# A change to a kernel

A Trainium2 kernel in raw Bass. Each change is traced through the code before it is run; then its result is given, and at the end why.

## The inputs

From the reference program:

~~~python
kernel_name = 'mk_adaln_d1_jaxref_r8_3ce4e8'
_drawn_inputs = setup_inputs
def setup_inputs(seed: int=0):
    np.random.seed(seed)
    _w = jnp.asarray
    def _L0_attn_setup():
        import jax, jax.numpy as jnp
        import numpy as np
        B, S, D = (4, 256, 128)
        H = 16
        HD = D // H
        key = jax.random.key(seed)
        ks = jax.random.split(key, 5)
        x = jax.random.normal(ks[0], (B, S, D), dtype=jnp.float32)
        w_qkv = jax.random.normal(ks[1], (3 * D, D), dtype=jnp.float32) * (1.0 / np.sqrt(D))
        b_qkv = jax.random.normal(ks[2], (3 * D,), dtype=jnp.float32) * 0.01
        w_out = jax.random.normal(ks[3], (D, D), dtype=jnp.float32) * (1.0 / np.sqrt(D))
        b_out = jax.random.normal(ks[4], (D,), dtype=jnp.float32) * 0.01
        return {'x': x, 'w_qkv': w_qkv, 'b_qkv': b_qkv, 'w_out': w_out, 'b_out': b_out}
    _L0_attn_in = _L0_attn_setup()
    def _L0_ffn_setup():
        import jax, jax.numpy as jnp
        import numpy as np
        import math
        DMODEL = 128
        DFF = 512
        NUM_EXPERTS = 8
        TOPK = 2
        CAP_FACTOR = 1.25
        EPS = 1.1920929e-07
        def _trunc_normal(key, shape, fan_in, scale=1.0):
            std = scale * (1.0 / fan_in) ** 0.5
            return jax.random.truncated_normal(key, -2.0, 2.0, shape, jnp.float32) * std
        key = jax.random.key(seed)
        ks = jax.random.split(key, 5)
        return {'x': jax.random.normal(ks[0], (2, 256, DMODEL), jnp.float32), 'router_weight': _trunc_normal(ks[1], (NUM_EXPERTS, DMODEL), DMODEL), 'ff_pre_act_weight': _trunc_normal(ks[2], (NUM_EXPERTS, DFF, DMODEL), DMODEL), 'gate_weight': _trunc_normal(ks[3], (NUM_EXPERTS, DFF, DMODEL), DMODEL), 'ff_post_act_weight': _trunc_normal(ks[4], (NUM_EXPERTS, DMODEL, DFF), DFF)}
    _L0_ffn_in = _L0_ffn_setup()
    _L0_c = _w((lambda *s: np.random.randn(*s).astype(np.float32) * 0.05)(4, 128))
    _L0_wmod = _w((lambda *s: np.random.randn(*s).astype(np.float32) * 0.05)(128, 6 * 128) * 128 ** (-0.5))
    _d = {'L0_attn_x': _L0_attn_in['x'], 'L0_attn_w_qkv': _L0_attn_in['w_qkv'], 'L0_attn_b_qkv': _L0_attn_in['b_qkv'], 'L0_attn_w_out': _L0_attn_in['w_out'], 'L0_attn_b_out': _L0_attn_in['b_out'], 'L0_ffn_router_weight': _L0_ffn_in['router_weight'], 'L0_ffn_ff_pre_act_weight': _L0_ffn_in['ff_pre_act_weight'], 'L0_ffn_gate_weight': _L0_ffn_in['gate_weight'], 'L0_ffn_ff_post_act_weight': _L0_ffn_in['ff_post_act_weight'], 'L0_c': _L0_c, 'L0_wmod': _L0_wmod}
    _x0 = _d['L0_attn_x']
    _d['L0_attn_x'] = jax.random.normal(jax.random.fold_in(jax.random.key(seed), 1), (4, 1024, 128), dtype=_x0.dtype)
    del _x0
    return _d
def setup_inputs(seed=0):
    import zlib
    import numpy as np
    out = dict(_drawn_inputs(seed))
    spreads = {}
    factors = {'L0_attn_b_qkv': 8.0, 'L0_attn_b_out': 8.0}
    for name, (base, spread) in spreads.items():
        noise = np.random.default_rng([zlib.crc32(name.encode()), seed]).standard_normal(out[name].shape)
        drawn = base * np.exp(spread * noise) if base else spread * noise
        out[name] = jnp.asarray(drawn.astype(out[name].dtype))
    for name, factor in factors.items():
        out[name] = (out[name] * factor).astype(out[name].dtype)
    return out
~~~

## The kernel

This version passes the check below. Parts that the changes do not touch are left out, as marked.

~~~python
from contextlib import ExitStack
import concourse.bass as bass
from concourse import mybir
ALU = mybir.AluOpType
ACT = mybir.ActivationFunctionType
F32 = mybir.dt.float32
BF16 = mybir.dt.bfloat16
F32R = mybir.dt.float32r
I32 = mybir.dt.int32
AX = mybir.AxisListType
P = 128
NB, S, D = 4, 1024, 128
H, HD = 16, 8
GH = 4
NG = H // GH
NN = NB * NG
T = NB * S
NT = T // P
BT = S // P
NE, F = 8, 512
CAP = 1280
SLOTS = NE * CAP
# ... lines 23 to 25 left out
ROW = D + 2
# ... lines 27 to 30 left out
SCALE = float(HD) ** -0.5
QUNITS = [
# ... lines 33 to 43 left out
KUNITS = [
# ... lines 45 to 50 left out
    [(3, 1, 0, 512, 0)],
    [(4, 1, 0, 512, 0)],
    [(5, 1, 128, 384, 0), (7, 1, 384, 128, 384)],
# ... lines 54 to 60 stand in the diff
    kb, qc, q0, w, col = piece
    return kb * P == qc * 512 + q0
MASKED = [any(diagonal(p) for p in kind) for kind in KUNITS]
NMASK = sum(MASKED)
# ... lines 65 to 70 stand in the diff
def build(nc, x, wqkvT, bqkv, bv, woT, bout, rT, w1T, wgT, w2T, cT, wmod, out):
    with ExitStack() as ctx:
        def sb(name, shape, dt=F32):
# ... lines 74 to 78 left out
        k_parts = dram("k_parts", [NN, 2, 3, 16, S], BF16)
        q_parts = dram("q_parts", [NN, 2, 3, 16, S], BF16)
        slot_rows = dram("slot_rows", [SLOTS, ROW])
# ... lines 82 to 89 left out
        identf = sb("identf", [P, P])
# ... lines 91 to 93 left out
        before = sb("before", [P, P], BF16)
# ... lines 95 to 101 left out
        vst = [sb(f"vst{i}", [P, BT, GH, 32]) for i in range(2)]
        osb = [sb(f"osb{i}", [P, 512]) for i in range(2)]
# ... lines 104 to 106 left out
        mT = sb("mT", [96, P], BF16)
# ... lines 108 to 129 left out
        rows = early[:, 3072:3072 + 2 * BT * ROW].rearrange("p (k t r) -> p k t r", k=2, t=BT)
# ... lines 131 to 138 left out
        idxb = sb("idxb", [P, 2, BT], I32)
# ... lines 140 to 158 left out
        prob_all = attention.enter_context(nc.sbuf_tensor("prob_all", [P, NP * GH * 512], F32))
        stacks = [stack[:, i * S:(i + 1) * S].bitcast(BF16).rearrange("p (h q) -> p h q", h=NP2)
                  for i in range(2 * NG)]
        qst, kst = stacks[:NG], stacks[NG:]
        probs = [prob_all[:, i * 2048:(i + 1) * 2048].rearrange("p (h q) -> p h q", h=GH) for i in range(NP)]
# ... lines 164 to 191 left out
        psum = ctx.enter_context(nc.psum_tensor("psum", [P, 8, 512], F32))
# ... lines 193 to 207 left out
        q_scores, maxed, k_scores, exped, masked = (
            sem(n) for n in ("q_scores", "maxed", "k_scores", "exped", "masked"))
        pv_done, o_copied, oT_mm, o_rec, o_norm = (
            sem(n) for n in ("pv_done", "o_copied", "oT_mm", "o_rec", "o_norm"))
        m_step, mT_mm, mT_copied, m_rows = (sem(n) for n in ("m_step", "mT_mm", "mT_copied", "m_rows"))
        pool_waited, act_waited, dve_waited = sem("pool_waited"), sem("act_waited"), sem("dve_waited")
        gates_folded, y_cont, yT_mm, yT_ready, proj_mm, bias_in, x1_ready = (
            sem(n) for n in ("gates_folded", "y_cont", "yT_mm", "yT_ready", "proj_mm", "bias_in", "x1_ready"))
        n2_stats, n2_aggr, n2_step, rstd2_ready, h2_step, h2_ready, h2_kept, h2T_mm, h2T_ready = (
            sem(n) for n in ("n2_stats", "n2_aggr", "n2_step", "rstd2_ready", "h2_step", "h2_ready", "h2_kept",
                             "h2T_mm", "h2T_ready"))
        logit_mm, logit_ready, route_step, lg_shifted, exp_l, chosen, prefix_mm, prefix_read, idx_ready, scattered = (
            sem(n) for n in ("logit_mm", "logit_ready", "route_step", "lg_shifted", "exp_l", "chosen", "prefix_mm",
# ... lines 221 to 239 left out
        gated, row_weights = (sem(n) for n in ("gated", "row_weights"))
        finished = [sem(f"finished{b}") for b in range(NB)]
# ... lines 242 to 249 stand in the diff
        def _(sp):
            sp.dma_start(ct[:], cT).then_inc(wmod_in, 16)
# ... lines 252 to 358 left out
        def _(pool):
# ... lines 360 to 439 left out
            def gather_heads(b):
                pool.wait_ge(o_norm, b * (2 * NG) + 2 * NG)
                pool.sem_inc(pool_waited, 1)
# ... lines 443 to 455 left out
            def second_norm(b, half):
                c = b * 2 + half
                second_deviation(b, half)
                h = rows[:, 0, 4 * half:4 * half + 4, 0:D]
                nc.gpsimd.tensor_tensor(h, xs[:, bass.ds(c * 4, 4), :],
                                        mv2[half][:, :, 0:1].to_broadcast([P, 4, D]), ALU.subtract
                                        ).then_inc(h2_step, 1)
                pool.wait_ge(rstd2_ready, c + 1)
# ... lines 464 to 469 stand in the diff
                                        ).then_inc(h2_step, 1)
                pool.wait_ge(h2_step, c * 3 + 3)
                pool.sem_inc(pool_waited, 1)
                nc.gpsimd.tensor_tensor(h, h, modrow[:, bass.ds(b, 1), 1, :].to_broadcast([P, 4, D]), ALU.add
                                        ).then_inc(h2_ready, 1)
            def keep_rows(b, half):
                c = b * 2 + half
                h = rows[:, 0, 4 * half:4 * half + 4, 0:D]
                pool.wait_ge(h2_ready, c + 1)
                pool.sem_inc(pool_waited, 1)
                nc.gpsimd.tensor_copy(rows[:, 1, 4 * half:4 * half + 4, 0:D], h).then_inc(h2_kept, 1)
                nc.gpsimd.tensor_copy(kept_rows[:, bass.ds(c * 4, 4), :], h).then_inc(h2_kept, 1)
# ... lines 482 to 499 stand in the diff
                    if MASKED[kind]:
                        pool.wait_ge(exped, n * NKU + GH * kind + GH)
                        pool.sem_inc(pool_waited, 1)
# ... lines 503 to 509 stand in the diff
                    if kind == 2:
                        if not last:
                            after(pool, pv_done, n * NK)
                            pool.sem_inc(pool_waited, 1)
                            stage_v(n + 1, (m + 1) % 2)
# ... lines 515 to 528 stand in the diff
                group(0, m, False, False)
            with pool.Fori(1, NB - 1) as b:
# ... lines 531 to 538 left out
            for half in range(2):
                pool.wait_ge(o_norm, 2 * NN - 1 + half)
# ... lines 541 to 549 left out
            def low_weights(e, q):
                pool.wait_ge(w_high, e + 1)
                pool.sem_inc(pool_waited, 1)
# ... lines 553 to 559 stand in the diff
            with pool.If(again > 0):
                pool.wait_ge(redo_idx, 3)
                for b in range(NB):
                    for k in range(2):
                        nc.gpsimd.tensor_copy(rows[:, k, :, 0:D], kept_rows[:, b * BT:b * BT + BT, :]
                                              ).then_inc(redo_rows, 1)
                    nc.gpsimd.tensor_copy(rows[:, :, :, D:D + 1].bitcast(I32).rearrange("p k t r -> p k (t r)"),
                                          dests[:, :, b * BT:b * BT + BT]).then_inc(redo_rows, 1)
                    nc.gpsimd.tensor_copy(rows[:, :, :, D + 1:ROW].rearrange("p k t r -> p k (t r)"),
# ... lines 569 to 577 left out
            pool.sem_inc(dispatched, 1)
            def send(j, q, before_it):
                e = j * 2 + q
                after(pool, sent[1 - q], (before_it + q) * (16 * ST))
                for n, (s0, ns) in enumerate(CH):
                    pool.wait_ge(y_ready, e * 3 + n + 1)
                    pool.sem_inc(pool_waited, 1)
# ... lines 585 to 603 left out
        def _(pe):
# ... lines 605 to 617 left out
            def turn_normed(b, half):
                pe.wait_ge(ln_norm, b * 2 + half + 1)
                for i in range(4):
                    mm = nc.tensor.transpose(psum[:, half, i * P:i * P + P], xn[half][:, i, :], identf[:])
                mm.then_inc(xT_mm, 1)
            def project(b, half):
# ... lines 624 to 629 left out
                for i in range(4):
                    mm = nc.tensor.matmul(psum[:, 6 + half, i * P:i * P + P], hT[half][:, i * P:i * P + P],
                                          wqkv_s[:, 2 * D:3 * D], start=True, stop=True)
                mm.then_inc(v_mm, 1)
# ... lines 634 to 644 left out
            def query_half(n, buf, u, e, fresh):
                if not fresh:
                    pe.wait_ge(maxed, n * NQU + u - 1)
                hp, kind = divmod(u, len(QUNITS))
                for i, k0, w, col, _ in QUNITS[kind]:
# ... lines 650 to 652 left out
                    mm = nc.tensor.matmul(o, qst[buf][r, hp, i * P:i * P + P], kst[buf][r, hp, k0:k0 + w],
                                          start=True, stop=not diag, skip_group_check=True)
                    if diag:
                        r = slice(64 * e, 64 * e + 64)
                        for j in range(2):
                            o = psum[:, QB[u % 2] + e, col + w - P + 64 * j:col + w - P + 64 * j + 64]
                            mm = nc.tensor.matmul(o, mask_q[r, e, j, :], mask_k[r, e, j, :],
                                                  start=False, stop=j == 1, skip_group_check=True)
                return mm
# ... lines 662 to 678 stand in the diff
                pieces = [(kind, p) for p in KUNITS[kind] if not (kind == 2 and p[1] == 1)]
# ... lines 680 to 693 stand in the diff
                    pe.wait_ge(exped, n * NKU + GH * kind + GH)
# ... lines 695 to 719 stand in the diff
                for i in range(4):
                    mm = nc.tensor.transpose(psum[:, bank, i * P:i * P + P], yc[half][:, i, :], identf[:])
                mm.then_inc(yT_mm, 1)
            def project_out(b, half, bank):
                pe.wait_ge(yT_ready, b * 2 + half + 1)
                for i in range(4):
                    mm = nc.tensor.matmul(psum[:, bank, i * P:i * P + P], yT[half][:, i * P:i * P + P],
                                          wog[:, bass.ds(b, 1), :].rearrange("p b d -> p (b d)"),
                                          start=True, stop=True)
                mm.then_inc(proj_mm, 1)
            def turn_h2(b, half, bank):
                pe.wait_ge(h2_ready, b * 2 + half + 1)
                for i in range(4):
                    mm = nc.tensor.transpose(psum[:, bank, i * P:i * P + P], rows[:, 0, 4 * half + i, 0:D], identf[:])
                mm.then_inc(h2T_mm, 1)
            def route_logits(b, bank):
                pe.wait_ge(h2T_ready, b * 2 + 2)
                for t in range(BT):
                    half, i = divmod(t, 4)
                    mm = nc.tensor.matmul(psum[:, bank, t * NE:t * NE + NE], h2T[half][:, i * P:i * P + P],
                                          rT_s[:], start=True, stop=True)
                mm.then_inc(logit_mm, 1)
            def prefix_counts(b, bank):
                pe.wait_ge(chosen, b + 1)
                m = maskbb[:].rearrange("p e t -> p (e t)")
                nc.tensor.matmul(psum[:, bank, 0:64], before[:], m, start=True, stop=True)
                nc.tensor.matmul(psum[:, bank, 64:128], onesb[:], m, start=True, stop=True).then_inc(prefix_mm, 1)
            def group(b, m, first, more, mix):
                n = b * NG + m
                nxt = (m + 1) % NG
# ... lines 750 to 757 stand in the diff
                        if QSTEP[u] + 1 == s and more > 0:
                            query_half(n + 1, nxt, u, 0, True).then_inc(q_scores, 1)
                        if QSTEP[u] == s - NKU and more > 1:
                            if u == 0:
                                pe.wait_ge(staged[(m + 2) % NG], (b + (m + 2) // NG) * 192 + 192)
# ... lines 763 to 840 stand in the diff
            for m in range(NG):
                group(0, m, m == 0, 2, False)
            with pe.Fori(1, NB - 1) as b:
                for m in range(NG):
# ... lines 845 to 853 stand in the diff
                turn_y(NB - 1, half, half)
            for half in range(2):
                project_out(NB - 1, half, 2 + half)
            for half in range(2):
                turn_h2(NB - 1, half, 4 + half)
            route_logits(NB - 1, PV)
            prefix_counts(NB - 1, MISC)
# ... lines 861 to 874 left out
            def turn_rows(e, q, n):
# ... lines 876 to 880 left out
                for i in range(ns):
                    mm = nc.tensor.transpose(psum[:, n % 2, i * P:i * P + P], xr[q][:, s0 + i, 0:D], identf[:])
                mm.then_inc(rT_mm, 1)
            def split_product(out_ap, left, right):
                for i, (a, b) in enumerate(((0, 0), (0, 1), (1, 0))):
                    mm = nc.tensor.matmul(out_ap, left[a], right[b], start=i == 0, stop=i == 2)
# ... lines 887 to 936 left out
        def _(act):
            act.wait_ge(wmod_in, 32)
            nc.scalar.activation(et[:], ct[:], ACT.Exp, scale=-1.0).then_inc(exp_c, 1)
            for b in range(NB):
                act.wait_ge(modrow_mm, b + 1)
                nc.scalar.activation(modrow[:, b, 0:2, :], psum[:, b, 0:256], ACT.Copy).then_inc(modrow_copied, 1)
                nc.scalar.activation(modrow[:, b, 2:4, :], psum[:, b, 256:512], ACT.Copy).then_inc(modrow_copied, 1)
            act.wait_ge(modcol_ready, 2)
            def modulate(b, half):
                act.wait_ge(xT_mm, b * 2 + half + 1)
                act.sem_inc(act_waited, 1)
# ... lines 948 to 958 left out
            def middle_parts(b, half):
                for j in range(2):
                    act.wait_ge(part_res, b * 4 + 2 * half + j + 1)
                    nc.scalar.activation(parts[b % 2][half][j][:, 1, :], pres[half][j], ACT.Copy).then_inc(part_mid, 1)
# ... lines 963 to 967 left out
                    modulate(b + 1, half)
                    middle_parts(b, half)
# ... lines 970 to 980 stand in the diff
                after(act, oT_mm, turned)
                nc.scalar.activation(osb[chunk][:], psum[:, PV, :], ACT.Copy).then_inc(o_copied, 1)
            def y_out(b, half, bank):
                act.wait_ge(yT_mm, b * 2 + half + 1)
                nc.scalar.activation(yT[half][:], psum[:, bank, :], ACT.Copy).then_inc(yT_ready, 1)
            def h2_out(b, half, bank):
                act.wait_ge(h2T_mm, b * 2 + half + 1)
                nc.scalar.activation(h2T[half], psum[:, bank, :], ACT.Copy).then_inc(h2T_ready, 1)
            def logits_exp(b):
                act.wait_ge(lg_shifted, b + 1)
                act.sem_inc(act_waited, 1)
                nc.scalar.activation(lg[:], lg[:], ACT.Exp).then_inc(exp_l, 1)
            def group(b, m, first, last, mix):
                n = b * NG + m
                for s in range(NKU):
# ... lines 996 to 1022 stand in the diff
                for m in range(NG):
                    group(b, m, False, False, True)
            for m in range(NG):
                group(NB - 1, m, False, m == NG - 1, True)
            out_copy(NN * NK, 1, NN * 2 - 2)
            for half in range(2):
                y_out(NB - 1, half, half)
            def high_weights(e, q, k):
                act.wait_ge(weights_in[q], k * 32 + 32)
                act.sem_inc(act_waited, 1)
                nc.scalar.activation(w_h[q][:], w_raw[q][:, 0:2 * F], ACT.Copy).then_inc(w_high, 1)
# ... lines 1034 to 1051 left out
            def results_out(e, q, n, par):
                s0, ns = CH[n]
                act.wait_ge(down_mm, e * 3 + n + 1)
                for i in range(ns):
                    ins = nc.scalar.activation(yo[q][:, s0 + i, :], psum[:, 6 + par, i * P:i * P + P], ACT.Copy,
                                               scale=weight_of[q][:, s0 + i:s0 + i + 1])
# ... lines 1058 to 1085 left out
        def _(dve):
# ... lines 1087 to 1164 left out
            def maximum(n, u):
                dve.wait_ge(q_scores, n * NQU + u + 1)
                hp, kind = divmod(u, len(QUNITS))
# ... lines 1168 to 1171 left out
            def negated_parts(n, first):
# ... lines 1173 to 1177 left out
                nc.vector.tensor_tensor(late[0], late[0], late[1], ALU.max).then_inc(m_step, 1)
                dve.wait_ge(m_step, k + 1)
# ... lines 1180 to 1182 left out
                nc.vector.tensor_scalar(high, top, -1.0, None, ALU.mult).then_inc(m_step, 1)
                dve.wait_ge(m_step, k + 2)
                nc.vector.scalar_tensor_tensor(out=res, in0=top, scalar=-1.0, in1=high,
                                               op0=ALU.mult, op1=ALU.subtract).then_inc(m_step, 1)
                dve.wait_ge(m_step, k + 3)
# ... lines 1188 to 1196 stand in the diff
                    ys[:, bass.ds(n, 1), 4 * chunk:4 * chunk + 4, :].rearrange("p n t (h d) -> p (n t) h d", h=GH),
                    o[:, :, :, 0:HD], rec[:].unsqueeze(3).to_broadcast([P, 4, GH, HD]),
                    ALU.mult).then_inc(o_norm, 1)
            rev_b = rev[:, 0:1, :].to_broadcast([P, BT, NE])
            def add_attention(b, half, bank):
                c = b * 2 + half
                dve.wait_ge(bias_in, c + 1)
                dve.wait_ge(proj_mm, c + 1)
                xv = xs[:, bass.ds(c * 4, 4), :]
                nc.vector.tensor_tensor(xv, psum[:, bank, :].rearrange("p (t d) -> p t d", t=4), xv,
                                        ALU.add).then_inc(x1_ready, 1)
            def second_stats(b, half):
                c = b * 2 + half
                dve.wait_ge(x1_ready, c + 1)
                dve.sem_inc(dve_waited, 1)
                for i in range(4):
                    ins = nc.vector.bn_stats(stats2[half][:, i, :], xs[:, bass.ds(c * 4 + i, 1), :])
                ins.then_inc(n2_stats, 1)
            def second_aggregates(b, half):
                c = b * 2 + half
                dve.wait_ge(n2_stats, c + 1)
                dve.sem_inc(dve_waited, 1)
                for i in range(4):
                    ins = nc.vector.bn_aggr(mv2[half][:, i, :], stats2[half][:, i, :])
                ins.then_inc(n2_aggr, 1)
                dve.wait_ge(n2_aggr, c + 1)
                nc.vector.tensor_scalar(vpe2[half][:], mv2[half][:, :, 1], EPS_LN, None, ALU.add
                                        ).then_inc(n2_step, 1)
# ... lines 1225 to 1234 left out
            def shifted_logits(b, bank):
                steps[0] = 0
                dve.wait_ge(logit_mm, b + 1)
                nc.vector.tensor_copy(lg[:], psum[:, bank, 0:BT * NE].rearrange("p (t e) -> p t e", t=BT)
                                      ).then_inc(logit_ready, 1)
                dve.wait_ge(logit_ready, b + 1)
                then(b, nc.vector.tensor_reduce(m1b, lg[:], AX.X, ALU.max))
                nc.vector.tensor_tensor(lg[:], lg[:], te(m1b), ALU.subtract).then_inc(lg_shifted, 1)
# ... lines 1243 to 1278 left out
            def ranks(b, bank):
                weights(b)
                dve.wait_ge(prefix_mm, b + 1)
                flat = [v[:].rearrange("p e t -> p (e t)") for v in (scanb, exclb, rankb)]
                tot = psum[:, bank, 64:128]
                then(b, nc.vector.tensor_tensor_scan(flat[0], onesf[:, 0:64], tot, 0.0, ALU.mult, ALU.add))
                then(b, nc.vector.tensor_tensor(flat[1], flat[0], tot, ALU.subtract))
                nc.vector.tensor_tensor(flat[2], psum[:, bank, 0:64], flat[1], ALU.add).then_inc(prefix_read, 1)
                then(b, nc.vector.tensor_tensor(shift[:], used[:], exclb[:, :, 0], ALU.subtract))
                dve.wait_ge(prefix_read, b + 1)
                then(b, nc.vector.tensor_tensor(rankb[:], rankb[:],
                                                shift[:].unsqueeze(2).to_broadcast([P, NE, BT]), ALU.add))
                nc.vector.tensor_tensor(used[:], shift[:], scanb[:, :, BT - 1], ALU.add)
            def slots(b):
# ... lines 1293 to 1296 left out
                for k, (oh, tmp, sl) in enumerate(((oh1, eqb, first1b), (oh2, tvb, first2b))):
                    then(b, nc.vector.tensor_tensor(tmp[:], oh[:, bass.ds(b * BT, BT), :], perm(overb[:]), ALU.mult))
                    then(b, nc.vector.tensor_reduce(sl, tmp[:], AX.X, ALU.add))
                    nc.vector.tensor_copy(idxb[:, k, :], sl).then_inc(idx_ready, 1)
                assert steps[0] == STEPS
            def group(b, m, first, more, mix):
                n = b * NG + m
                p = b - 1
                for s in range(NKU):
                    for u in range(NQU):
                        if QSTEP[u] == s and more > 0:
                            maximum(n + 1, u)
                        if QSTEP[u] == s - NKU and more > 1:
                            maximum(n + 2, u)
# ... lines 1311 to 1329 stand in the diff
                        second_choice(p)
                    if mix and m == 3 and s == 8:
                        slots(p)
            for u in range(NQU):
                maximum(0, u)
            negated_parts(0, True)
            dve.wait_ge(iotas, 5)
# ... lines 1337 to 1343 left out
            with dve.Fori(1, NB - 1) as b:
                for m in range(NG):
# ... lines 1346 to 1352 stand in the diff
            for half in range(2):
                second_stats(b, half)
                second_aggregates(b, half)
            for half in range(2):
                c = b * 2 + half
                h = rows[:, 0, 4 * half:4 * half + 4, 0:D]
# ... lines 1359 to 1390 left out
            def prefix(k):
# ... lines 1392 to 1525 left out
    rows = np.concatenate([order, D + order, np.arange(2 * D, 3 * D)])
# ... lines 1527 to 1548 left out
~~~

## The check

Each version is built for the chip and then run in the instruction-level simulator with its race detector on. The run must end, and the outputs must be finite and agree with the reference within bounds. A version can fail by a data race, a semaphore race, a deadlock, NaN or inf, wrong values, a read of memory that it has not written, or a refusal by the build. The simulator fills memory that was never written with NaN and refuses most reads of bytes that still belong to an earlier tile. The race detector takes semaphore waits and drains, with what follows from them, as order. Queue order serves between TensorE's matmuls and transposes, except in the row-tile case below; on another engine it does not order a compute instruction's write after an earlier compute instruction's read, whatever the distance. It also counts as data races, when nothing orders them, two engines on one PSUM bank and 32-partition quadrant, reads included; two matmuls from different row tiles of one tiling mode into one bank and quadrant; and two Pool instructions in which different Q7 cores both read or both write the same 16 partitions, the cores being counted from each operand's start partition. A wait on an engine's compute instruction covers its earlier compute instructions. Most reads of SBUF or PSUM bytes last written under another tensor's name are refused, padding included.

## Change 1, to the kernel above

~~~diff
--- before.py
+++ after.py
@@ -54,7 +54,8 @@
 ]
 NK = len(KUNITS)
 NKU = GH * NK
-NP = 3
+NP = 4
+PACE = [0, 3, 5, 7, 9, 11, 13, 16]
 NP2 = GH // 2
 KR, KM = 48, 51
 def diagonal(piece):
@@ -65,6 +66,26 @@
 QSTEP = [2 * u - 12 for u in range(NQU)]
 EARLY = sum(q < 0 for q in QSTEP)
 NSTEP, MSTEP = 23, 29
+COMMON = {10: ("late_out",), 20: ("early_out",), MSTEP: ("maxima",)}
+VBEGIN = [9, 11, 15, 21, 24, 28, 32, 35, None]
+VEND = [None, 13, 17, 23, 26, 30, 34, None, None]
+MIXED = [
+    {17: ("heads0",), 26: ("heads1",)},
+    {2: ("added0",), 12: ("added1",), 26: ("rows0",)},
+    {6: ("rows1",), 14: ("logits",)},
+    {5: ("prefix",)},
+]
+def ring(mix, m):
+    slots = []
+    for s in range(NKU):
+        if s == NKU - 3:
+            more = 3 + sum(len(v) for k, v in COMMON.items() if k > s)
+            slots += ["none"] * (-(len(slots) + more) % 3)
+        slots.append(s)
+        slots += (MIXED[m].get(s, ()) if mix else ()) + COMMON.get(s, ())
+    assert len(slots) % 3 == 0 and slots[-3:] == [NKU - 3, NKU - 2, NKU - 1]
+    return slots
+RINGS = [[ring(mix, m) for m in range(NG)] for mix in (False, True)]
 def after(engine, semaphore, count):
     if not (isinstance(count, int) and count <= 0):
         engine.wait_ge(semaphore, count)
@@ -242,8 +263,10 @@
         ended = sem("ended")
         block = ctx.enter_context(nc.Block())
         QB = [0, 2]
-        KB = [4, 5]
+        KB = [4, 5, 7]
         PV, MISC = 6, 7
+        def bank_of(mix, m, user):
+            return KB[RINGS[mix][m].index(user) % 3]
         def masks_before(kind):
             return sum(MASKED[:kind])
         @block.sync
@@ -464,6 +487,9 @@
                 pool.wait_ge(h2_step, c * 3 + 1)
                 nc.gpsimd.tensor_tensor(h, h, rstd2[half][:].unsqueeze(2).to_broadcast([P, 4, D]), ALU.mult
                                         ).then_inc(h2_step, 1)
+            def second_scale(b, half):
+                c = b * 2 + half
+                h = rows[:, 0, 4 * half:4 * half + 4, 0:D]
                 pool.wait_ge(h2_step, c * 3 + 2)
                 pool.sem_inc(pool_waited, 1)
                 nc.gpsimd.tensor_tensor(h, h, modrow[:, bass.ds(b, 1), 2, :].to_broadcast([P, 4, D]), ALU.mult
@@ -482,18 +508,19 @@
             def row_dests(b):
                 nc.gpsimd.tensor_copy(rows[:, :, :, D:D + 1].bitcast(I32).rearrange("p k t r -> p k (t r)"),
                                       dests[:, :, bass.ds(b * BT, BT)]).then_inc(dest_in, 1)
-            def scatter(b):
+            def scatter_ready(b):
                 pool.wait_ge(row_weights, b + 1)
                 pool.wait_ge(idx_ready, b * 2 + 2)
                 pool.wait_ge(h2_kept, b * 4 + 4)
                 pool.wait_ge(dest_in, b + 1)
                 pool.wait_ge(filled, 32 * NG)
                 pool.sem_inc(pool_waited, 1)
-                for t in range(BT):
-                    for k in range(2):
-                        nc.gpsimd.indirect_dma_start(
-                            slot_rows, bass.IndirectOffsetOnAxis(ap=idxb[:, k, t:t + 1], axis=0),
-                            rows[:, k, t, :], None, bounds_check=SLOTS - 1, oob_is_err=False).then_inc(scattered, 16)
+            def scatter_rows(first, last):
+                for i in range(first, last):
+                    t, k = divmod(i, 2)
+                    nc.gpsimd.indirect_dma_start(
+                        slot_rows, bass.IndirectOffsetOnAxis(ap=idxb[:, k, t:t + 1], axis=0),
+                        rows[:, k, t, :], None, bounds_check=SLOTS - 1, oob_is_err=False).then_inc(scattered, 16)
             def group(b, m, last, mix):
                 n = b * NG + m
                 for kind in range(NK):
@@ -503,7 +530,7 @@
                         done = [p for p in KUNITS[kind] if diagonal(p)]
                         for piece in done:
                             col = piece[4]
-                            v = probs[kind % NP][:, :, col:col + P]
+                            v = probs[(m + kind) % NP][:, :, col:col + P]
                             ins = nc.gpsimd.affine_select(out=v, in_=v, compare_op=ALU.is_ge, fill=0.0, base=0,
                                                           pattern=[[0, GH], [1, P]], channel_multiplier=-1)
                         ins.then_inc(masked, 1)
@@ -515,14 +542,26 @@
                         if mix and m == 0:
                             gather_heads(b - 1)
                         if mix and m == 1:
-                            for half in range(2):
-                                second_norm(b - 1, half)
+                            second_norm(b - 1, 0)
+                            second_scale(b - 1, 0)
+                    if mix and m == 1 and kind == 6:
+                        pool.wait_ge(m_step, (n + 2) * 5)
+                        second_norm(b - 1, 1)
+                    if mix and m == 1 and kind == 7:
+                        second_scale(b - 1, 1)
+                    if kind == 2:
                         if mix and m == 2:
                             row_dests(b - 1)
                             for half in range(2):
                                 keep_rows(b - 1, half)
-                        if mix and m == 3:
-                            scatter(b - 1)
+                    if mix and m == 3:
+                        if kind == 2:
+                            scatter_ready(b - 1)
+                        if kind >= 2:
+                            if not MASKED[kind]:
+                                pool.wait_ge(exped, n * NKU + GH * kind + GH)
+                                pool.sem_inc(pool_waited, 1)
+                            scatter_rows(PACE[kind - 2], PACE[kind - 1])
                 if mix and m == 3:
                     pool.wait_ge(scattered, b * (32 * BT))
             for m in range(NG):
@@ -553,7 +592,8 @@
                 nc.gpsimd.tensor_tensor(w_l[q][:], w_raw[q][:, 0:2 * F], w_h[q][:].bitcast(F32), ALU.subtract).then_inc(w_low, 1)
             for q in range(2):
                 low_weights(q, q)
-            scatter(NB - 1)
+            scatter_ready(NB - 1)
+            scatter_rows(0, 2 * BT)
             pool.wait_ge(redo_ready, 1)
             again = pool.value_load(redo[0:1, 0:1], min_val=0, max_val=1)
             pool.wait_ge(scattered, NB * 32 * BT)
@@ -662,17 +702,15 @@
             def query_unit(n, buf, u, fresh):
                 query_half(n, buf, u, 1, fresh)
                 query_half(n, buf, u, 0, True).then_inc(q_scores, 1)
-            def max_rows(n):
+            def max_rows(n, bank):
                 pe.wait_ge(m_step, (n + 1) * 5)
-                nc.tensor.transpose(psum[:, MISC, :].bitcast(BF16)[0:96, 0:P],
+                nc.tensor.transpose(psum[:, bank, :].bitcast(BF16)[0:96, 0:P],
                                     mparts[:].rearrange("p e a h i -> p (e a h i)"), identb[:]).then_inc(mT_mm, 1)
-            def key_unit(n, buf, s, fresh):
-                if not fresh:
-                    pe.wait_ge(exped, n * NKU + s - 1)
+            def key_unit(n, buf, s, bank):
                 kind, h = divmod(s, GH)
                 r, hp = slice(64 * (h % 2), 64 * (h % 2) + KM), h // 2
                 for kb, qc, q0, w, col in KUNITS[kind]:
-                    mm = nc.tensor.matmul(psum[:, KB[s % 2], col:col + w], kst[buf][r, hp, kb * P:kb * P + P],
+                    mm = nc.tensor.matmul(psum[:, bank, col:col + w], kst[buf][r, hp, kb * P:kb * P + P],
                                           qst[buf][r, hp, qc * 512 + q0:qc * 512 + q0 + w], start=True, stop=True)
                 mm.then_inc(k_scores, 1)
             def value_pieces(kind):
@@ -680,14 +718,14 @@
                 if kind == 3:
                     pieces += [(2, KUNITS[2][1])]
                 return pieces
-            def value_products(buf, kind, pieces):
+            def value_products(m, kind, pieces):
                 for k, (kb, qc, q0, w, col) in pieces:
                     for h in range(GH):
-                        mm = nc.tensor.matmul(psum[32 * h:32 * h + 32, PV, q0:q0 + w], vst[buf][:, kb, h, :],
-                                              probs[k % NP][:, h, col:col + w],
+                        mm = nc.tensor.matmul(psum[32 * h:32 * h + 32, PV, q0:q0 + w], vst[m % 2][:, kb, h, :],
+                                              probs[(m + k) % NP][:, h, col:col + w],
                                               start=kind in (0, 3) and k == kind, stop=False, skip_group_check=True)
                 return mm
-            def values_begin(n, buf, kind):
+            def values_begin(n, m, kind):
                 if MASKED[kind]:
                     pe.wait_ge(masked, n * NMASK + masks_before(kind) + 1)
                 else:
@@ -695,25 +733,22 @@
                 first = value_pieces(kind)[0]
                 k, (kb, qc, q0, w, col) = first
                 if kind in (0, 3):
-                    mm = value_products(buf, kind, [first])
+                    mm = value_products(m, kind, [first])
                     if kind == 0:
                         mm.then_inc(pv_done, 1)
                 else:
-                    value_products(buf, kind, [(k, (kb, qc, q0, w // 2, col))])
-            def values_end(buf, kind):
+                    value_products(m, kind, [(k, (kb, qc, q0, w // 2, col))])
+            def values_end(m, kind):
                 (k, (kb, qc, q0, w, col)), *others = value_pieces(kind)
                 if kind == 3:
-                    value_products(buf, kind, others).then_inc(pv_done, 1)
+                    value_products(m, kind, others).then_inc(pv_done, 1)
                 elif kind:
-                    value_products(buf, kind, [(k, (kb, qc, q0 + w // 2, w - w // 2, col + w // 2))] + others
+                    value_products(m, kind, [(k, (kb, qc, q0 + w // 2, w - w // 2, col + w // 2))] + others
                                    ).then_inc(pv_done, 1)
-            def values(n, buf, kind):
-                values_begin(n, buf, kind)
-                values_end(buf, kind)
-            def turn(count, chunk):
+            def turn(count, chunk, bank):
                 pe.wait_ge(o_copied, count)
                 for i in range(4):
-                    mm = nc.tensor.transpose(psum[:, MISC, i * P:i * P + P], osb[chunk][:, i * P:i * P + P], identf[:])
+                    mm = nc.tensor.transpose(psum[:, bank, i * P:i * P + P], osb[chunk][:, i * P:i * P + P], identf[:])
                 mm.then_inc(oT_mm, 1)
             def turn_y(b, half, bank):
                 pe.wait_ge(y_cont, b * 2 + half + 1)
@@ -750,8 +785,39 @@
                 p = b - 1
                 pe.wait_ge(m_rows, n * 32 + 32)
                 pe.wait_ge(v_staged, n + 5)
+                slots = RINGS[mix][m]
+                def absent(user):
+                    return user == "none" or (user == "late_out" and first) or (user == "maxima" and more == 0)
+                def take(user):
+                    i = slots.index(user)
+                    j = i - 3
+                    while j >= 0 and absent(slots[j]):
+                        j -= 3
+                    if j < 0:
+                        if not first:
+                            pe.wait_ge(exped, n * NKU + j + 1)
+                    elif isinstance(slots[j], int):
+                        pe.wait_ge(exped, n * NKU + slots[j] + 1)
+                    elif slots[j] == "late_out":
+                        pe.wait_ge(o_norm, 2 * n)
+                    elif slots[j] == "early_out":
+                        pe.wait_ge(o_norm, 2 * n + 1)
+                    elif slots[j] == "maxima":
+                        pe.wait_ge(mT_copied, n + 2)
+                    elif slots[j] in ("heads0", "heads1"):
+                        pe.wait_ge(yT_ready, p * 2 + 1 + (slots[j] == "heads1"))
+                    elif slots[j] in ("added0", "added1"):
+                        pe.wait_ge(x1_ready, p * 2 + 1 + (slots[j] == "added1"))
+                    elif slots[j] in ("rows0", "rows1"):
+                        pe.wait_ge(h2T_ready, p * 2 + 1 + (slots[j] == "rows1"))
+                    elif slots[j] == "logits":
+                        pe.wait_ge(logit_ready, p + 1)
+                    else:
+                        assert slots[j] == "prefix"
+                        pe.wait_ge(prefix_read, p + 1)
+                    return KB[i % 3]
                 for s in range(NKU):
-                    key_unit(n, m, s, first and s < 2)
+                    key_unit(n, m, s, take(s))
                     for u in range(NQU):
                         if QSTEP[u] == s and more > 0:
                             query_half(n + 1, nxt, u, 1, False)
@@ -763,78 +829,49 @@
                             query_half(n + 2, (m + 2) % NG, u, 1, False)
                         if QSTEP[u] + 1 == s - NKU and more > 1:
                             query_half(n + 2, (m + 2) % NG, u, 0, True).then_inc(q_scores, 1)
-                    if mix and s == 2 and m == 1:
-                        pe.wait_ge(mT_copied, n + 1)
-                        project_out(p, 0, MISC)
-                    if mix and s == 2 and m == 2:
-                        pe.wait_ge(mT_copied, n + 1)
-                        turn_h2(p, 1, MISC)
-                    if s == 3 and not first:
-                        values(n - 1, (m + 1) % 2, 8)
-                    if mix and s == 5 and m == 3:
-                        pe.wait_ge(mT_copied, n + 1)
-                        prefix_counts(p, MISC)
+                    if mix and m == 0 and s in (17, 26):
+                        half = int(s == 26)
+                        turn_y(p, half, take(f"heads{half}"))
+                    if mix and m == 1 and s in (2, 12):
+                        half = int(s == 12)
+                        project_out(p, half, take(f"added{half}"))
+                    if mix and m == 1 and s == 26:
+                        turn_h2(p, 0, take("rows0"))
+                    if mix and m == 2 and s == 6:
+                        turn_h2(p, 1, take("rows1"))
+                    if mix and m == 2 and s == 14:
+                        route_logits(p, take("logits"))
+                    if mix and m == 3 and s == 5:
+                        prefix_counts(p, take("prefix"))
                     if s == 10 and not first:
-                        if not mix or m == 0:
-                            pe.wait_ge(mT_copied, n + 1)
-                        elif m == 1:
-                            pe.wait_ge(x1_ready, p * 2 + 1)
-                        elif m == 2:
-                            pe.wait_ge(h2T_ready, p * 2 + 2)
-                        else:
-                            pe.wait_ge(prefix_read, p + 1)
-                        turn(2 * n, 1)
-                    if s % 4 == 3 and s >= 7:
-                        kind = s // 4 - 1
-                        if kind == 0:
-                            after(pe, o_copied, 2 * n)
-                        if kind == 3:
-                            pe.wait_ge(o_copied, 2 * n + 1)
-                        values_begin(n, m % 2, kind)
-                    if s % 4 == 1 and s >= 9:
-                        values_end(m % 2, s // 4 - 2)
-                    if s == NKU - 1:
-                        values_end(m % 2, NK - 2)
-                    if mix and s == 17 and m == 0:
-                        pe.wait_ge(o_norm, 2 * n)
-                        turn_y(p, 0, MISC)
-                    if mix and s == 14 and m == 1:
-                        pe.wait_ge(o_norm, 2 * n)
-                        project_out(p, 1, MISC)
-                    if mix and s == 14 and m == 2:
-                        pe.wait_ge(o_norm, 2 * n)
-                        route_logits(p, MISC)
-                    if s == 22:
-                        if mix and m == 0:
-                            pe.wait_ge(yT_ready, p * 2 + 1)
-                        elif mix and m == 1:
-                            pe.wait_ge(x1_ready, p * 2 + 2)
-                        elif mix and m == 2:
-                            pe.wait_ge(logit_ready, p + 1)
-                        else:
-                            after(pe, o_norm, 2 * n)
-                        turn(2 * n + 1, 0)
-                    if mix and s == 26 and m == 0:
-                        pe.wait_ge(o_norm, 2 * n + 1)
-                        turn_y(p, 1, MISC)
-                    if mix and s == 26 and m == 1:
-                        pe.wait_ge(o_norm, 2 * n + 1)
-                        turn_h2(p, 0, MISC)
+                        turn(2 * n, 1, take("late_out"))
+                    if s == 20:
+                        turn(2 * n + 1, 0, take("early_out"))
                     if s == MSTEP and more > 0:
-                        if mix and m == 0:
-                            pe.wait_ge(yT_ready, p * 2 + 2)
-                        elif mix and m == 1:
-                            pe.wait_ge(h2T_ready, p * 2 + 1)
-                        else:
-                            pe.wait_ge(o_norm, 2 * n + 1)
-                        max_rows(n + 1)
+                        max_rows(n + 1, take("maxima"))
+                    if not first:
+                        if s == 1:
+                            values_end(m + 3, 7)
+                        if s == 3:
+                            values_begin(n - 1, m + 3, 8)
+                        if s == 5:
+                            values_end(m + 3, 8)
+                    if s == 9:
+                        after(pe, o_copied, 2 * n)
+                    if s == 21:
+                        pe.wait_ge(o_copied, 2 * n + 1)
+                    for kind in range(NK):
+                        if VBEGIN[kind] == s:
+                            values_begin(n, m, kind)
+                        if VEND[kind] == s:
+                            values_end(m, kind)
             pe.wait_ge(part_res, 4 * NB)
             pe.wait_ge(v_ready, 2 * NB)
             pe.wait_ge(staged[0], 192)
             pe.wait_ge(stacks_clear, 1)
             for u in range(NQU):
                 query_unit(0, 0, u, u < 2)
-            max_rows(0)
+            max_rows(0, MISC)
             pe.wait_ge(staged[1], 192)
             for u in range(EARLY):
                 query_unit(1, 1, u, False)
@@ -845,9 +882,11 @@
                     group(b, m, False, 2, True)
             for m in range(NG):
                 group(NB - 1, m, False, min(2, NG - 1 - m), True)
-            values(NN - 1, (NN - 1) % 2, 8)
-            pe.wait_ge(o_norm, 2 * NN - 1)
-            turn(2 * NN, 1)
+            values_end(NG - 1, 7)
+            values_begin(NN - 1, NG - 1, 8)
+            values_end(NG - 1, 8)
+            pe.wait_ge(exped, NN * NKU)
+            turn(2 * NN, 1, MISC)
             pe.wait_ge(o_norm, 2 * NN)
             pe.wait_ge(exped, NN * NKU)
             for half in range(2):
@@ -970,11 +1009,11 @@
             for half in range(2):
                 high_parts(NB - 1, half)
                 middle_parts(NB - 1, half)
-            def max_copy(n):
+            def max_copy(n, bank):
                 act.wait_ge(mT_mm, n + 1)
                 if not (isinstance(n, int) and n == 0):
                     act.wait_ge(m_rows, n * 32)
-                nc.scalar.activation(mT[:], psum[:, MISC, :].bitcast(BF16)[0:96, 0:P], ACT.Copy
+                nc.scalar.activation(mT[:], psum[:, bank, :].bitcast(BF16)[0:96, 0:P], ACT.Copy
                                      ).then_inc(mT_copied, 1)
             def out_copy(count, chunk, turned):
                 act.wait_ge(pv_done, count)
@@ -996,27 +1035,27 @@
                     kind, h = divmod(s, GH)
                     if h == 0:
                         if kind >= NP:
-                            act.wait_ge(pv_done, n * NK + (4 if kind == 5 else kind - 2))
+                            act.wait_ge(pv_done, n * NK + (4 if kind == 6 else kind - 3))
                         elif not first:
-                            act.wait_ge(pv_done, n * NK + kind - 2)
+                            act.wait_ge(pv_done, n * NK + kind - 3)
                     act.wait_ge(k_scores, n * NKU + s + 1)
-                    nc.scalar.activation(probs[kind % NP][:, h, :], psum[:, KB[s % 2], :], ACT.Exp,
-                                         scale=SCALE).then_inc(exped, 1)
-                    if s == 5 and not first:
+                    nc.scalar.activation(probs[(m + kind) % NP][:, h, :], psum[:, bank_of(mix, m, s), :],
+                                         ACT.Exp, scale=SCALE).then_inc(exped, 1)
+                    if s == 6 and not first:
                         out_copy(n * NK, 1, n * 2 - 2)
-                    if s == 17:
+                    if s == 18:
                         out_copy(n * NK + 3, 0, n * 2 - 1)
                     if mix and m == 0 and s in (18, 27):
-                        y_out(b - 1, s // 27, MISC)
+                        y_out(b - 1, s // 27, bank_of(mix, m, f"heads{s // 27}"))
                     if mix and m == 1 and s == 27:
-                        h2_out(b - 1, 0, MISC)
-                    if mix and m == 2 and s == 3:
-                        h2_out(b - 1, 1, MISC)
+                        h2_out(b - 1, 0, bank_of(mix, m, "rows0"))
+                    if mix and m == 2 and s == 7:
+                        h2_out(b - 1, 1, bank_of(mix, m, "rows1"))
                     if mix and m == 2 and s == 20:
                         logits_exp(b - 1)
                     if s == MSTEP and not last:
-                        max_copy(n + 1)
-            max_copy(0)
+                        max_copy(n + 1, bank_of(mix, m, "maxima"))
+            max_copy(0, MISC)
             for m in range(NG):
                 group(0, m, m == 0, False, False)
             with act.Fori(1, NB - 1) as b:
@@ -1188,9 +1227,9 @@
                 nc.vector.tensor_copy(mid, res).then_inc(m_step, 1)
                 dve.wait_ge(m_step, k + 4)
                 nc.vector.tensor_tensor(low, res, mid, ALU.subtract).then_inc(m_step, 1)
-            def normed(count, n, chunk):
+            def normed(count, n, chunk, bank):
                 dve.wait_ge(oT_mm, count)
-                o = psum[:, MISC, :].rearrange("p (t h d) -> p t h d", t=4, h=GH)
+                o = psum[:, bank, :].rearrange("p (t h d) -> p t h d", t=4, h=GH)
                 nc.vector.reciprocal(rec[:].unsqueeze(3), o[:, :, :, HD:HD + 1]).then_inc(o_rec, 1)
                 dve.wait_ge(o_rec, count)
                 nc.vector.tensor_tensor(
@@ -1311,19 +1350,19 @@
                     if s == NSTEP and more > 0:
                         negated_parts(n + 1, False)
                     if mix and m == 3 and s == 6:
-                        ranks(p, MISC)
-                    if s == 12 and not first:
-                        normed(n * 2, n - 1, 1)
-                    if s == 24:
-                        normed(n * 2 + 1, n, 0)
-                    if mix and m == 1 and s in (4, 16):
-                        add_attention(p, s // 16, MISC)
-                    if mix and m == 1 and s in (6, 18):
-                        second_stats(p, s // 18)
-                    if mix and m == 1 and s in (8, 20):
-                        second_aggregates(p, s // 20)
+                        ranks(p, bank_of(mix, m, "prefix"))
+                    if s == 11 and not first:
+                        normed(n * 2, n - 1, 1, bank_of(mix, m, "late_out"))
+                    if s == 21:
+                        normed(n * 2 + 1, n, 0, bank_of(mix, m, "early_out"))
+                    if mix and m == 1 and s in (3, 13):
+                        add_attention(p, s // 13, bank_of(mix, m, f"added{s // 13}"))
+                    if mix and m == 1 and s in (5, 15):
+                        second_stats(p, s // 15)
+                    if mix and m == 1 and s in (7, 17):
+                        second_aggregates(p, s // 17)
                     if mix and m == 2 and s == 16:
-                        shifted_logits(p, MISC)
+                        shifted_logits(p, bank_of(mix, m, "logits"))
                     if mix and m == 2 and s == 24:
                         first_choice(p)
                     if mix and m == 3 and s == 2:
@@ -1346,7 +1385,7 @@
                     group(b, m, False, 2, True)
             for m in range(NG):
                 group(NB - 1, m, False, min(2, NG - 1 - m), True)
-            normed(NN * 2, NN - 1, 1)
+            normed(NN * 2, NN - 1, 1, MISC)
             b = NB - 1
             for half in range(2):
                 add_attention(b, half, 2 + half)
~~~

### Trace

1. Diff inventory, in order.
- `NP` goes 3→4. New `PACE`, `COMMON`, `VBEGIN`, `VEND`, `MIXED`, `ring`, `RINGS`.
- `KB` becomes `[4, 5, 7]`, with `bank_of`. Bank 7 (`MISC`) now also takes key scores.
- Pool: `second_norm` is split into `second_norm`/`second_scale`, and half 1 moves to kinds 6 and 7 behind `m_step`. `scatter` is split into `scatter_ready` and paced `scatter_rows`. The mask index becomes `(m + kind) % NP`.
- PE: `max_rows`, `key_unit` and `turn` take a bank, value products take `m`, and the fixed MISC waits give way to `take(user)`. Value steps follow `VBEGIN`/`VEND`. The tail is reworked.
- ACT: `max_copy`, the `pv_done` thresholds, the probs index, banks, and steps 5→6, 17→18 and 3→7.
- DVE: `normed` at steps 11 and 21, attention at 3/13, 5/15 and 7/17, and banks from the ring. `shifted_logits` stays at step 16.

2. Space: `prob_all` grows by one 2048-float slot, 8 KiB per partition. The total cannot be formed from the printed lines.

3. Probs rotation. Each group has nine kinds, so the global unit number 9n+kind mod 4 equals (m+kind) mod 4. Kind k overwrites kind k-4. Kind 4 waits n*9+1, met by kind 0's begin at s=9. Kind 5 waits +2 (end at 13). Kind 6 waits +4, because kind 3 still reads kind 2's second piece (end at 23). Kind 7 waits +5 (26) and kind 8 waits +6 (30). In the next group, kind 0 waits n*9-3, which is the old kind 5, and kind 3 waits n*9, which is the old kind 8 (PE s=5). ACT step 12 needs only that. Closed by these thresholds.

4. Scatter pacing. Kinds 2 to 8 take `PACE` pairs 0-3, 3-5, 5-7, 7-9, 9-11, 11-13 and 13-16. That is 16 DMAs, adding 256 to `scattered`, and the final wait is `b * 256`. Counts agree.

5. Could unit s=2 of the first group write bank 7 while ACT still reads the first maxima there? `take` adds no wait when `j < 0` and `first`. The group begins with `pe.wait_ge(m_rows, 32)`; those rows are DMAs out of `mT`, which is written by the ACT copy. The issuing lines are left out, but rows coming from `mT` must follow that copy.

6. Ring lengths. Plain group: 36 keys + 3 common = 39. Mixed m=0 is 41+1 pad, m=1 is 42, m=2 is 41+1 and m=3 is 40+2. Each ends on keys 33, 34, 35 in banks 4, 5, 7, so `exped, n * NKU + j + 1` for j=-3 gives n*36-2, the completion of key 33. Bank succession across groups is right.

7. Ring waits against DVE progress. DVE runs `maximum(n + 1, u)` at `QSTEP[u] == s` before that step's other work, and `maximum` waits `q_scores, n * NQU + u + 1`. PE increments `q_scores` only in `if QSTEP[u] + 1 == s`, the half-0 call, after `key_unit` of that step. DVE at even step t therefore cannot pass until PE has issued step t+1.
- Plain group: `early_out` has index 22, and index 25 is s=23, waiting `o_norm` 2n+1. DVE step 21 needs PE step 21. Passes.
- `late_out`: index 11, and index 14 is s=13. DVE step 11 needs PE step 11. Passes.
- Mixed m=0: `heads0` is index 19, and index 22 is s=20. ACT copies after exp 18. Passes. `heads1` is index 30, and index 33 is s=29; ACT copies after exp 27. Passes.
- Mixed m=1: `added0` is index 3, and index 6 is s=5. DVE step 3 needs PE step 3. Passes. `added1` is index 15, and index 18 is s=15. DVE step 13 needs PE step 13. Passes.
- Mixed m=3: `prefix` is index 6, and index 9 is s=8. DVE `ranks` at step 6 needs PE step 7. Passes.

8. Mixed m=2, by hand. Keys 0 to 6 are indices 0 to 6, `rows1` is 7, keys 7 to 10 are 8 to 11 and `late_out` is 12. Keys 11 to 14 are 13 to 16, `logits` is 17, key 15 is 18, key 16 is 19 and key 17 is 20. `rows1` gates index 10, s=9, and ACT's copy is after exp 7. Passes. For s=17, `take(17)` looks at index 17, `logits`, and issues `pe.wait_ge(logit_ready, p + 1)` ahead of `key_unit` 17 and ahead of the query halves of step 17.

9. Who raises `logit_ready`? Only `shifted_logits`, called by DVE within the groups with `m == 2 and s == 16`. Before it, in the same step, DVE runs `maximum(n + 1, u)` for 2u-12 = 16, so u=14. Does u=14 exist? Eight query blocks with causal key widths total 36*128 = 4608 columns, nine units of 512, times two head pairs gives NQU=18. The last QSTEP is then 22, agreeing with `NSTEP` 23. So u=14 exists, and `more` is 2 in the loop.

10. Concrete values, b=1, m=2, n=6, p=0. DVE at step 16 waits `q_scores` >= 7*18+15 = 141. PE through step 16 has issued u up to 13 of group 7: u=13 has QSTEP 14 and increments at s=15, giving 140. Step 16 issues half 1 of u=14 without an increment; half 0, which carries the 141st, is at s=17 behind `take(17)`. PE waits `logit_ready` >= 1, and DVE is still at 0. Could early queries of n+2 supply the count? They are issued at s=24 and later, behind the same PE wait. Could the DVE queue reach `shifted_logits` first? The `maximum` wait stands ahead of it on the same sequencer. The cycle is closed: PE key 17 → DVE logits read → DVE maximum 14 → PE query half 0 of step 17. The old code put its `logit_ready` wait at s=22, past this point.

11. Remaining places. Pool's `m_step` wait at (n+2)*5 comes from DVE step 23, and PE needs Pool's kind 6 only at s=32. Tail: `values_end(NG-1,7)`, begin 8, end 8, then `exped` NN*36 before bank 7. Both close.

12. Forecast: groups of batch 0 and mixed m=0, m=1 show no fault, and the circular wait in the first mixed m=2 group is independent of timing. No ordering fault was found that would be met earlier. The run is expected to stop there with PE and DVE waiting on each other.

Verdict before the run: it deadlocks (chance of passing: 4 in 100).

### Result

The version deadlocked.

~~~text
DeadlockException: Deadlock detected!
simulate(): machine quiescent with 33 timeline(s) still parked — deadlock:
  core 0 I-10699: parked on SemWait { wait: SyncWait { sync_type: semaphore, id: 141, ant_name: Some("q_scores"), wait_mode: sem_ge_reg, wait_value: None, wait_reg: Some("DVE_tmp_10696") }, receive_overhead_ns: 7 }
  core 0 I-336: parked on SemWait { wait: SyncWait { sync_type: semaphore, id: 153, ant_name: Some("mT_copied"), wait_mode: sem_ge_reg, wait_value: None, wait_reg: Some("SP_tmp_247") }, receive_overhead_ns: 0 }
  core 0 I-4633: parked on SemWait { wait: SyncWait { sync_type: semaphore, id: 175, ant_name: Some("logit_ready"), wait_mode: sem_ge_reg, wait_value: None, wait_reg: Some("PE_PE___fori_3424_i_snap_3427") }, receive_overhead_ns: 29 }
[cut]
~~~

## Trying a fix

Steps 8 to 10 found it: the message shows PE parked on `logit_ready` and the DVE timeline on `q_scores`. DVE must read the logits before `maximum(n + 1, 14)`; step 15 is after `route_logits` at 14 and needs nothing from key 17.

~~~diff
--- before.py
+++ after.py
@@ -1362,5 +1362,5 @@
                     if mix and m == 1 and s in (7, 17):
                         second_aggregates(p, s // 17)
-                    if mix and m == 2 and s == 16:
+                    if mix and m == 2 and s == 15:
                         shifted_logits(p, bank_of(mix, m, "logits"))
                     if mix and m == 2 and s == 24:
~~~

At DVE step 15 the last maximum is u=13, whose `q_scores` increment comes in PE step 15. PE reaches it without `logit_ready`, so the logits are read and key 17 proceeds. Counts, banks and space stay unchanged. The remaining risk is a race or a second circular wait after this point, in left-out Pool or DVE lines or in the paced scatter; the printed ring waits all close. Chance of passing: 80 in 100.

The patched version passed the check.

The run confirms that the cycle is gone and that no second circular wait or race shows; the patched version was not run on a chip. The patch cures the fault: PE still takes the logits bank again at key 17 behind `logit_ready`, and only DVE's read moves ahead of `maximum(n + 1, 14)`. No wait is added, the ring, the pacing and the four `probs` slots stay, and the printed code shows no other place to mend.

## Why change 1 failed

The deciding rule comes from the code: each queue stops at an unmet wait, and nothing behind that wait can supply a count. A chip would hang too. The Trainium skill's "Debugging Trainium Hangs" names unsatisfiable semaphore waits as a cause.

Before the change PE waited for `logit_ready` only at `s == 22`, after the `q_scores` increment for u=14 at step 17.

The trace in hindsight. The forecast of a deadlock was right. Steps 8 to 10 decided it, and they hold.

Step 3 is false at "Kind 7 waits +5 (26) and kind 8 waits +6 (30)". The code's `(4 if kind == 6 else kind - 3)` gives +4 for kind 7 (kind 3's end, s=23) and +5 for kind 8 (kind 4's end, s=26). The slots overwritten are those of kinds 3 and 4, so its closure still holds.

Step 7 is too narrow in saying that PE increments `q_scores` "only" under `QSTEP[u] + 1 == s`. The early queries increment it under `QSTEP[u] + 1 == s - NKU`, and `query_unit` does so before the first group. Its rule for even steps still holds, since the early half 0 also comes one step after DVE's `maximum`.

Step 11 is false at "PE needs Pool's kind 6 only at s=32". Kind 6 is `[(3, 1, 0, 512, 0)]`, the third unit from the end of nine, and has no diagonal piece, so `values_begin` waits there on `exped`, not on Pool. The next mask that PE needs is kind 7's, at s=35, which Pool reaches after its `m_step` wait. DVE meets that wait from step 23, so the closure still holds.

Step 5 rested on left-out lines for the `m_rows` DMAs. Step 9 derived NQU=18 from causal widths, because most of `QUNITS` is not printed. `NSTEP` 23 agrees.

The failing run did not reach the groups and the tail of batch NB-1. The patched version ran through them and passed, and the space total that step 2 left open fits.

To carry over. When a change moves a wait on a consumer to an earlier step, check every wait that the consumer's engine must pass in its own queue before it signals, and whether any count needed there is supplied, directly or through another engine, only after the moved wait.
